# A change to a kernel

A Trainium2 kernel in Tile. Each change is traced through the code before it is run; then its result is given, and at the end why.

## The inputs

The reference program's inputs, by name, type and shape:

~~~text
x: float32 [128, 128, 256]
adj: float32 [128, 128, 128]
L0_gnn_w_se: float32 [3, 256]
L0_gnn_b_se: float32 [3]
L0_gnn_conv1_w: float32 [256, 256, 1]
L0_gnn_bn1_g: float32 [256]
L0_gnn_bn1_b: float32 [256]
L0_gnn_bn1_m: float32 [256]
L0_gnn_bn1_v: float32 [256]
L0_gnn_conv2_w: float32 [256, 256, 17]
L0_gnn_bn2_g: float32 [256]
L0_gnn_bn2_b: float32 [256]
L0_gnn_bn2_m: float32 [256]
L0_gnn_bn2_v: float32 [256]
L0_gnn_w_msg: float32 [256, 256]
L0_gnn_b_msg: float32 [256]
L0_gnn_w_ih: float32 [768, 512]
L0_gnn_b_ih: float32 [768]
L0_gnn_w_hh: float32 [768, 256]
L0_gnn_b_hh: float32 [768]
L1_gnn_W1: float32 [5, 256, 512]
L1_gnn_b1: float32 [5, 512]
L1_gnn_W2: float32 [5, 512, 256]
L1_gnn_b2: float32 [5, 256]
L1_gnn_fusion_w: float32 [5]
~~~

## The kernel

This version passes the check below.

~~~python
from contextlib import ExitStack
import concourse.bass as bass
import concourse.tile as tile
from concourse import mybir
from concourse.masks import make_identity
from concourse._compat import with_exitstack
F32 = mybir.dt.float32
AF = mybir.ActivationFunctionType
ALU = mybir.AluOpType
AX = mybir.AxisListType
P = 128
EPS = 1e-5
KW = 17
PAD = 8
BB = 4
HG = 64
OUTW = 64
LW = 80
NP_ = LW // 2
WCH = 64
NR = 2 * LW - P
PARTS = [32, 32, 32, 24, 8]
NN = 25
HID = 512
GROUPS = [
    (25, [(0, 25)]),
    (9, [(0, 9)]),
    (7, [(0, 1), (9, 6)]),
    (6, [(6, 3), (12, 3)]),
    (6, [(3, 3), (9, 3)]),
]
def _packs(size, s):
    k = -(-size * s // (P // s * s))
    b = [j * size // k for j in range(k + 1)]
    return [(b[j], b[j + 1] - b[j]) for j in range(k)]
def _chunks(size):
    out, n = [], 513
    for g, (s, _) in enumerate(GROUPS):
        for b0, nb in _packs(size, s):
            if n + nb * s > 512:
                out.append([])
                n = 0
            out[-1].append((g, b0, nb))
            n += nb * s
    return out
V_BN1, V_BN2, V_IH, V_HH, V_B1, V_B2 = 0, 8, 16, 22, 28, 48
NV = 58
STOP = object()
@with_exitstack
def gnn_kernel(ctx: ExitStack, tc: tile.TileContext, io, out: bass.AP):
    nc = tc.nc
    x, adjT = io["x"], io["adjT"]
    B, N, D = x.shape
    C = D // P
    NBLK = B // BB
    T = BB * N
    NBH = HG // BB
    NH = B // HG
    cst = ctx.enter_context(tc.tile_pool(name="cst", bufs=1))
    front = ExitStack()
    hc = front.enter_context(tc.tile_pool(name="hc", bufs=1))
    dram = ctx.enter_context(tc.tile_pool(name="dram", bufs=1, space=bass.MemoryType.DRAM))
    psum = ctx.enter_context(tc.tile_pool(name="psum", bufs=8, space=bass.MemoryType.PSUM))
    def bank():
        return psum.tile([P, 512], F32, tag="bank", name="bank")
    def row(name, n):
        return bass.AP(tensor=io[name].tensor, offset=io[name].offset, ap=[[0, P], [1, n]])
    gt = hc.tile([P, LW], F32)
    nc.sync.dma_start(gt, io["gt"])
    vec = cst.tile([P, NV], F32)
    nc.sync.dma_start(vec, io["vec"])
    fd = hc.tile([P, 2 * LW], F32)
    nc.sync.dma_start(fd, io["fd"])
    idm = cst.tile([P, N], F32)
    nc.sync.dma_start(idm, io["idm"])
    wc1 = hc.tile([P, C, D], F32)
    nc.sync.dma_start(wc1, io["wc1"].rearrange("(c p) o -> p c o", p=P))
    ident = cst.tile([P, P], F32)
    make_identity(nc, ident)
    mhalf = cst.tile([P, BB], F32)
    nc.gpsimd.memset(mhalf, -0.5)
    bn = cst.tile([P, 2, 2, C], F32)
    for j, v0 in enumerate((V_BN1, V_BN2)):
        g, b, m, v = (vec[:, v0 + 2 * q:v0 + 2 * q + 2] for q in range(4))
        sc, sh = bn[:, j, 0, :], bn[:, j, 1, :]
        ve = cst.tile([P, C], F32, name=f"bnve{j}")
        nc.vector.tensor_scalar(ve, v, EPS, None, op0=ALU.add)
        rs = cst.tile([P, C], F32, name=f"bnrs{j}")
        nc.gpsimd.tensor_tensor(rs, ve, mhalf[:, :C], op=ALU.pow)
        nc.vector.tensor_mul(sc, g, rs)
        nc.vector.tensor_mul(ve, m, sc)
        nc.vector.tensor_sub(sh, b, ve)
    sc2, sh2 = bn[:, 1, 0, :], bn[:, 1, 1, :]
    bnb = hc.tile([P, 2 * C, P], F32)
    nc.vector.tensor_copy(bnb, bn[:, 0].rearrange("p q c -> p (q c)")[:, :, None].to_broadcast([P, 2 * C, P]))
    psb = bank()
    for q in range(2 * C):
        nc.tensor.matmul(psb[:, q * P:(q + 1) * P], bnb[:, q, :], ident, start=True, stop=True)
    bnr = hc.tile([P, 2, D], F32)
    nc.scalar.copy(bnr.rearrange("p q d -> p (q d)"), psb)
    sh1 = bnr[:, 1, :]
    nc.vector.tensor_mul(wc1, wc1, bnr[:, 0:1, :].to_broadcast([P, C, D]))
    brz = cst.tile([P, 4], F32)
    nc.vector.tensor_add(brz, vec[:, V_IH:V_IH + 4], vec[:, V_HH:V_HH + 4])
    wms = cst.tile([P, C, D + 3], F32)
    bms = cst.tile([P, D + 3], F32)
    wih = cst.tile([P, 2 * C, 3 * D], F32)
    whh = cst.tile([P, C, 3 * D], F32)
    fw = cst.tile([P, 5], F32)
    def layernorm(wk, dst, src, n):
        st = wk.tile([P, BB, 6], F32, tag="st", name="st", bufs=2)
        mv = wk.tile([P, BB, 2], F32, tag="mv", name="mv", bufs=2)
        for b in range(BB):
            nc.vector.bn_stats(st[:n, b, :], src[:n, b, :])
            nc.vector.bn_aggr(mv[:n, b, :], st[:n, b, :])
        ve = wk.tile([P, BB], F32, tag="ve", name="ve", bufs=2)
        nc.vector.tensor_scalar(ve[:n], mv[:n, :, 1], EPS, None, op0=ALU.add)
        rs = wk.tile([P, BB], F32, tag="rs", name="rs", bufs=2)
        nc.gpsimd.tensor_tensor(rs[:n], ve[:n], mhalf[:n, :BB], op=ALU.pow)
        for b in range(BB):
            nc.vector.tensor_scalar(dst[:n, b, :], src[:n, b, :], mv[:n, b, 0:1], rs[:n, b:b + 1],
                                    op0=ALU.subtract, op1=ALU.mult)
    htd = [dram.tile([P, C, T], F32, tag=f"ht{i}", name=f"htd{i}") for i in range(NBLK)]
    vd = dram.tile([C, D // WCH, P, LW, WCH], F32, tag="vd", name="vd")
    yd = [dram.tile([HG, 2, LW, D], F32, tag=f"yd{h}", name=f"yd{h}") for h in range(NH)]
    def weight_spectra(pool, c, q):
        w2 = pool.tile([P, WCH // 4, P], F32, tag="w2", name="w2", bufs=2)
        nc.sync.dma_start(w2, io["w2t"][:, c, q])
        sp = pool.tile([P, LW, WCH], F32, tag="sp", name="sp", bufs=2)
        for t in range(WCH // 16):
            ps = [bank() for _ in range(4)]
            for j in range(4):
                for r in range(4):
                    nc.tensor.matmul(ps[r][:, j * LW:(j + 1) * LW], w2[32 * r:32 * r + KW, 4 * t + j, :],
                                     gt[32 * r:32 * r + KW, :], start=True, stop=True)
            for r in range(4):
                o0 = t * 16 + 4 * r
                dst, s = sp[:, :, o0:o0 + 4], ps[r][:, :4 * LW].rearrange("p (j d) -> p d j", j=4)
                if r % 2:
                    nc.vector.tensor_copy(dst, s)
                else:
                    nc.scalar.copy(dst, s)
            yield
        nc.sync.dma_start(vd[c, q], sp)
    def head(wk, X, i):
        ln = wk.tile([P, BB, D], F32, tag="ln", name="ln", bufs=3)
        nc.sync.dma_start(ln, x[i * BB:(i + 1) * BB].rearrange("b n d -> n b d"))
        layernorm(wk, ln, ln, P)
        ht = wk.tile([P, C, T], F32, tag="ht", name="ht", bufs=2)
        for c in range(C):
            ps = bank()
            for b in range(BB):
                nc.tensor.transpose(ps[:, b * N:(b + 1) * N], ln[:, b, c * P:(c + 1) * P], ident)
            nc.scalar.activation(ht[:, c, :], ps, AF.Relu)
        nc.scalar.dma_start(htd[i], ht)
        h1 = wk.tile([P, BB, D], F32, tag="h1", name="h1", bufs=2)
        for h in range(BB // 2):
            ps = bank()
            pv = ps.rearrange("p (b d) -> p b d", b=2)
            for bb in range(2):
                b = 2 * h + bb
                for c in range(C):
                    nc.tensor.matmul(pv[:, bb, :], ht[:, c, b * N:(b + 1) * N], wc1[:, c, :],
                                     start=c == 0, stop=c == C - 1)
            hv = h1[:, 2 * h:2 * h + 2, :]
            nc.vector.tensor_tensor(hv, pv, sh1[:, None, :].to_broadcast([P, 2, D]), op=ALU.add)
            nc.scalar.activation(hv, hv, AF.Relu)
        yield
        g0 = (i * BB) % HG
        for c in range(C):
            xv = X[:, c].rearrange("p a k (w g) -> p (a k) w g", w=2)
            for h in range(BB // 2):
                ps = bank()
                for bb in range(2):
                    nc.tensor.matmul(ps[:, bb * 2 * LW:(bb + 1) * 2 * LW], h1[:, 2 * h + bb, c * P:(c + 1) * P], fd,
                                     start=True, stop=True)
                s = ps[:, :4 * LW].rearrange("p (g w d) -> p d w g", g=2, w=2)
                dst = xv[:, :, :, g0 + 2 * h:g0 + 2 * h + 2]
                for w in range(2):
                    if h:
                        nc.vector.tensor_copy(dst[:, :, w], s[:, :, w])
                    else:
                        nc.scalar.copy(dst[:, :, w], s[:, :, w])
        yield
    def heads(wk, X, h, between=None):
        todo = None
        for i in range(h * NBH, (h + 1) * NBH):
            nxt = head(wk, X, i)
            next(nxt)
            if between:
                between()
            if todo:
                next(todo)
            todo = nxt
        next(todo)
    def spectral(bp, X, h):
        for p0 in range(0, NP_, 4):
            ys = bp.tile([P, 4, 2, D], F32, tag="ys", name="ys", bufs=2)
            for p in range(p0, p0 + 4):
                if p % 2 == 0:
                    v = bp.tile([P, C, D // WCH, 4, WCH], F32, tag="v", name="v", bufs=3)
                    for c in range(C):
                        nc.sync.dma_start(v[:, c], vd[c, :, :, 2 * p:2 * p + 4, :].rearrange("q i d o -> i q d o"))
                vr, vi = v[:, :, :, 2 * (p % 2), :], v[:, :, :, 2 * (p % 2) + 1, :]
                a, d = X[:, :, p, 0, :], X[:, :, p, 1, :]
                y = ys[:, p - p0]
                ps = bank()
                if p == 0:
                    for k, (u, w) in enumerate(((a, vr), (d, vi))):
                        for c in range(C):
                            nc.tensor.matmul(ps[:, k * D:(k + 1) * D], u[:, c], w[:, c], start=c == 0, stop=c == C - 1)
                    nc.scalar.copy(y.rearrange("p k o -> p (k o)"), ps)
                    continue
                s = bp.tile([P, C, P], F32, tag="s", name="s", bufs=2)
                nc.vector.scalar_tensor_tensor(s, a, -2.0, d, op0=ALU.mult, op1=ALU.subtract)
                vs = bp.tile([P, C, D // WCH, WCH], F32, tag="vs", name="vs", bufs=3)
                nc.gpsimd.tensor_tensor(vs, vr, vi, op=ALU.add)
                p1 = bank()
                for c in range(C):
                    nc.tensor.matmul(p1[:, :D], a[:, c], vs[:, c], start=c == 0, stop=c == C - 1)
                k1 = bp.tile([P, D], F32, tag="k1", name="k1", bufs=2)
                nc.scalar.copy(k1, p1[:, :D])
                for k, (u, w) in enumerate(((s, vi), (d, vr))):
                    for c in range(C):
                        nc.tensor.matmul(ps[:, k * D:(k + 1) * D], u[:, c], w[:, c], start=c == 0, stop=c == C - 1)
                nc.vector.tensor_tensor(y, ps.rearrange("p (k o) -> p k o", k=2),
                                        k1[:, None, :].to_broadcast([P, 2, D]), op=ALU.add)
            for w in range(2):
                nc.scalar.dma_start(yd[h][:, w, 2 * p0:2 * p0 + 8, :].rearrange("g d o -> g (d o)"),
                                    ys[w * HG:(w + 1) * HG].rearrange("p a k o -> p (a k o)"))
    sw = [cst.tile([P, n, 3, P], F32, name=f"sw{k}") for k, n in enumerate((3, 3, 2))]
    def gate_blocks(k):
        w, c0 = (whh, 0) if k == 2 else (wih, 2 * k)
        v = w[:, c0:c0 + 2, :].rearrange("p c (g q m) -> p c g q m", g=3, q=2)[:, :, :2 if k == 2 else 3]
        return v[:, 0, :, 0], v[:, 1, :, 0], v[:, 0, :, 1], v[:, 1, :, 1]
    def gate_weights():
        tt = nc.gpsimd.tensor_tensor
        for k in range(3):
            a11, a12, a21, a22 = gate_blocks(k)
            s2, s3, s4 = (sw[k][:, :, j] for j in range(3))
            tt(s3, a11, a21, op=ALU.subtract)
            tt(a21, a21, a22, op=ALU.add)
            tt(s2, a21, a11, op=ALU.subtract)
            tt(s4, a12, s2, op=ALU.subtract)
    with front as es:
        xp = es.enter_context(tc.tile_pool(name="xp", bufs=1))
        hk = es.enter_context(tc.tile_pool(name="hk", bufs=1))
        X = xp.tile([P, C, NP_, 2, P], F32)
        with ExitStack() as ws:
            wp = ws.enter_context(tc.tile_pool(name="wp", bufs=1))
            spectra = [weight_spectra(wp, c, q) for c in range(C) for q in range(D // WCH)]
            def some_spectra():
                for _ in range(4):
                    while spectra and next(spectra[0], STOP) is STOP:
                        spectra.pop(0)
            heads(hk, X, 0, some_spectra)
            while spectra:
                some_spectra()
        bp = es.enter_context(tc.tile_pool(name="bp", bufs=1))
        nc.sync.dma_start(wms, io["wms"].rearrange("(c p) o -> p c o", p=P))
        nc.sync.dma_start(bms, row("bms", D + 3))
        nc.sync.dma_start(fw, row("fw", 5))
        nc.sync.dma_start(wih, io["wih"].rearrange("(c p) o -> p c o", p=P))
        nc.sync.dma_start(whh, io["whh"].rearrange("(c p) o -> p c o", p=P))
        spectral(bp, X, 0)
        gate_weights()
        for h in range(1, NH):
            heads(hk, X, h)
            spectral(bp, X, h)
    wk = ctx.enter_context(tc.tile_pool(name="wk", bufs=1))
    l1 = ctx.enter_context(tc.tile_pool(name="l1", bufs=2))
    loaded, hts = {}, {}
    def load(i):
        h, g0 = divmod(i * BB, HG)
        ht = wk.tile([P, C, T], F32, tag="ht", name="ht", bufs=3)
        nc.sync.dma_start(ht, htd[i])
        at = wk.tile([P, BB, N], F32, tag="at", name="at", bufs=2)
        nc.sync.dma_start(at, adjT[i * BB:(i + 1) * BB].rearrange("b m n -> m b n"))
        y = yd[h].rearrange("g w d o -> g (w d) o")[g0:g0 + BB]
        ym = wk.tile([P, BB, D], F32, tag="ym", name="ym", bufs=2)
        nc.sync.dma_start(ym, y[:, :P, :].rearrange("g r o -> r g o"))
        yr = wk.tile([P, D], F32, tag="yr", name="yr", bufs=2)
        for b in range(BB):
            nc.sync.dma_start(yr[b * NR:(b + 1) * NR, :], y[b, P:, :])
        loaded[i] = at, ym, yr
        hts[i] = ht
    idr = wk.tile([P, T], F32)
    nc.sync.dma_start(idr, io["idr"])
    lr = wk.tile([P, 2, BB, 32], F32)
    nc.gpsimd.memset(lr, 0.0)
    nc.gpsimd.memset(lr[:, 0, :, 3:4], -1.0)
    nc.gpsimd.memset(lr[:, 1, :, 4:5], 1.0)
    fmx = cst.tile([P, 1], F32)
    nc.vector.reduce_max(fmx, fw, axis=AX.X)
    fsb = cst.tile([P, 5], F32)
    nc.vector.tensor_scalar(fsb, fw, fmx, None, op0=ALU.subtract)
    fex = cst.tile([P, 5], F32)
    nc.scalar.activation(fex, fsb, AF.Exp)
    fsm = cst.tile([P, 1], F32)
    nc.vector.reduce_sum(fsm, fex, axis=AX.X)
    frc = cst.tile([P, 1], F32)
    nc.vector.reciprocal(frc, fsm)
    nw = cst.tile([P, 5], F32)
    nc.vector.tensor_scalar(nw, fex, frc, None, op0=ALU.mult)
    nb2 = cst.tile([P, 5, C], F32)
    nc.vector.tensor_mul(nb2, vec[:, V_B2:V_B2 + 5 * C].rearrange("p (g c) -> p g c", c=C),
                         nw[:, :, None].to_broadcast([P, 5, C]))
    bmask = {}
    for s in [s for s, _ in GROUPS] + [32]:
        if s in bmask:
            continue
        nb = P // s
        bm = cst.tile([P, nb], F32, name=f"bm{s}")
        nc.gpsimd.memset(bm, 1.0)
        nc.gpsimd.affine_select(out=bm, in_=bm, compare_op=ALU.is_ge, fill=0.0, base=0,
                                pattern=[[-s, nb]], channel_multiplier=1)
        nc.gpsimd.affine_select(out=bm, in_=bm, compare_op=ALU.is_ge, fill=0.0, base=s - 1,
                                pattern=[[s, nb]], channel_multiplier=-1)
        bmask[s] = bm
    A_s, xcs, xns, ts, msgs, outs, lrs, xts = ({} for _ in range(8))
    def conv_out(i):
        ht = hts[i]
        _, ym, yr = loaded[i]
        xc = wk.tile([P, C, T], F32, tag="xc", name="xc", bufs=2)
        for o in range(C):
            ps = bank()
            nc.tensor.matmul(ps, yr[:, o * P:(o + 1) * P], idr, start=True, stop=False)
            for b in range(BB):
                nc.tensor.matmul(ps[:, b * N:(b + 1) * N], ym[:, b, o * P:(o + 1) * P], idm,
                                 start=False, stop=b == BB - 1)
            u = wk.tile([P, T], F32, tag="el", name="u", bufs=2)
            nc.vector.scalar_tensor_tensor(u, ps, sc2[:, o:o + 1], ht[:, o, :], op0=ALU.mult, op1=ALU.add)
            nc.scalar.activation(xc[:, o, :], u, AF.Relu, bias=sh2[:, o:o + 1])
            yield
        xcs[i] = xc
    def messages(i):
        ht = hts[i]
        msg = wk.tile([P, BB, D], F32, tag="msg", name="msg", bufs=1)
        for b in range(BB):
            ps = bank()
            for c in range(C):
                nc.tensor.matmul(ps[:, :D + 3], ht[:, c, b * N:(b + 1) * N], wms[:, c, :], start=c == 0, stop=c == C - 1)
            nc.vector.tensor_tensor(msg[:, b, :], ps[:, :D], bms[:, :D], op=ALU.add)
            nc.vector.tensor_tensor(lr[:, 1, b, 0:3], ps[:, D:D + 3], bms[:, D:], op=ALU.add)
            if b % 2:
                nc.scalar.activation(msg[:, b - 1:b + 1, :], msg[:, b - 1:b + 1, :], AF.Relu)
                if b == 1:
                    yield
        msgs[i] = msg
        sv = lr[:, 1, :, 0:3]
        nc.vector.tensor_scalar(lr[:, 0, :, 0:3], sv, 2.0, None, op0=ALU.mult)
        s2 = wk.tile([P, BB, 3], F32, tag="sse", name="sse", bufs=2)
        nc.vector.tensor_mul(s2, sv, sv)
        nc.vector.reduce_sum(lr[:, 1, :, 3:4], s2, axis=AX.X)
        nc.vector.tensor_scalar(lr[:, 0, :, 4:5], lr[:, 1, :, 3:4], -1.0, None, op0=ALU.mult)
        yield
    def edge_terms(i):
        ps = bank()
        for k in range(2):
            nc.tensor.transpose(ps[:, k * P:(k + 1) * P], lr[:, k].rearrange("p b r -> p (b r)"), ident)
        lt = wk.tile([P, P], F32, tag="lt", name="lt", bufs=2)
        nc.scalar.copy(lt, ps[:, :P])
        rt = wk.tile([P, BB, N], F32, tag="rt", name="rt", bufs=1)
        nc.vector.tensor_tensor(rt, ps[:, None, P:2 * P].to_broadcast([P, BB, N]),
                                bmask[32][:, :, None].to_broadcast([P, BB, N]), op=ALU.mult)
        lrs[i] = lt, rt
    def edges(i):
        at, _, _ = loaded.pop(i)
        lt, rt = lrs.pop(i)
        pd = bank()
        nc.tensor.matmul(pd, lt, rt.rearrange("p b n -> p (b n)"), start=True, stop=True)
        e = wk.tile([P, BB, N], F32, tag="e", name="e", bufs=1)
        nc.scalar.activation(e.rearrange("p b n -> p (b n)"), pd, AF.Exp)
        nc.vector.tensor_mul(e, e, at)
        A_s[i] = e
    def x_nmp(i):
        e, msg = A_s.pop(i), msgs.pop(i)
        xn = wk.tile([P, C, T], F32, tag="xn", name="xn", bufs=2)
        for c in range(C):
            ps = bank()
            for b in range(BB):
                nc.tensor.matmul(ps[:, b * N:(b + 1) * N], msg[:, b, c * P:(c + 1) * P], e[:, b, :],
                                 start=True, stop=True)
            if c:
                nc.vector.tensor_copy(xn[:, c, :], ps)
            else:
                nc.scalar.copy(xn[:, c, :], ps)
            yield
        xns[i] = xn
    H = T // 2
    def quarters(d):
        return d[:, 0, :H], d[:, 0, H:], d[:, 1, :H], d[:, 1, H:]
    def gate_inputs(i):
        tt = []
        for k, (d, eng) in enumerate(((xcs[i], nc.gpsimd), (xns[i], nc.vector), (hts[i], nc.gpsimd))):
            t = wk.tile([P, 4, H], F32, tag=f"t{k}", name=f"t{k}")
            b11, b12, b21, b22 = quarters(d)
            eng.tensor_tensor(t[:, 0], b12, b11, op=ALU.subtract)
            eng.tensor_tensor(t[:, 1], b22, t[:, 0], op=ALU.subtract)
            eng.tensor_tensor(t[:, 2], b22, b12, op=ALU.subtract)
            eng.tensor_tensor(t[:, 3], t[:, 1], b21, op=ALU.subtract)
            tt.append(t)
        ts[i] = tt
    def gates(i, between, nxt):
        ht, ins, tt = hts.pop(i), (xcs.pop(i), xns.pop(i)), ts.pop(i)
        ins = ins + (ht,)
        def small(name):
            return wk.tile([P, H], F32, tag=name, name=name, bufs=2)
        def unit(g, pairs, dst, order, hook=None):
            got = {}
            for j in order:
                ps = bank()[:, :H]
                for n, k in enumerate(pairs):
                    a11, a12, s1, a22 = (v[:, g] for v in gate_blocks(k))
                    s2, s3, s4 = (sw[k][:, g, m] for m in range(3))
                    b11, b12, b21, b22 = quarters(ins[k])
                    t1, t2, t3, t4 = (tt[k][:, m] for m in range(4))
                    w, d = ((a11, b11), (a12, b21), (s4, b22), (a22, t4), (s1, t1), (s2, t2), (s3, t3))[j - 1]
                    nc.tensor.matmul(ps, w, d, start=n == 0, stop=n == len(pairs) - 1)
                if j == 1:
                    got["m1"] = small("m1")
                    nc.scalar.copy(got["m1"], ps)
                elif j == 2:
                    nc.vector.tensor_tensor(dst[:, 0, :H], ps, got["m1"], op=ALU.add)
                elif j == 6:
                    got["u2"] = small("u2")
                    nc.vector.tensor_tensor(got["u2"], ps, got["m1"], op=ALU.add)
                elif j == 5:
                    got["m5"] = small("m5")
                    nc.scalar.copy(got["m5"], ps)
                    got["u4"] = small("u4")
                    nc.gpsimd.tensor_tensor(got["u4"], got["u2"], got["m5"], op=ALU.add)
                elif j == 3:
                    nc.vector.tensor_tensor(dst[:, 0, H:], ps, got["u4"], op=ALU.add)
                elif j == 7:
                    got["u3"] = small("u3")
                    nc.vector.tensor_tensor(got["u3"], ps, got["u2"], op=ALU.add)
                    nc.gpsimd.tensor_tensor(dst[:, 1, H:], got["u3"], got["m5"], op=ALU.add)
                else:
                    nc.vector.tensor_tensor(dst[:, 1, :H], got["u3"], ps, op=ALU.subtract)
                    if hook:
                        hook()
                count[0] += 1
                if count[0] % 2 == 0:
                    between()
        count = [0]
        o = wk.tile([P, C, T], F32, tag="o", name="o", bufs=2)
        r = o
        unit(0, (2, 0, 1), r, (1, 2, 6, 5, 3, 7, 4))
        for q in range(C):
            nc.scalar.activation(r[:, q, :], r[:, q, :], AF.Sigmoid, bias=brz[:, q:q + 1])
        phs = []
        for q in range(C):
            ps = bank()
            for c in range(C):
                col = 2 * D + q * P
                nc.tensor.matmul(ps, whh[:, c, col:col + P], ht[:, c, :], start=c == 0, stop=c == C - 1)
            phs.append(ps)
        between()
        for q in range(C):
            nc.vector.scalar_tensor_tensor(r[:, q, :], phs[q], vec[:, V_HH + 4 + q:V_HH + 5 + q], r[:, q, :],
                                           op0=ALU.add, op1=ALU.mult)
        nn = wk.tile([P, C, T], F32, tag="nn", name="nn", bufs=1)
        unit(2, (0, 1), nn, (1, 2, 6, 5, 3, 7, 4))
        for q in range(C):
            nc.vector.tensor_add(nn[:, q, :], nn[:, q, :], r[:, q, :])
            nc.scalar.activation(nn[:, q, :], nn[:, q, :], AF.Tanh, bias=vec[:, V_IH + 4 + q:V_IH + 5 + q])
        z = wk.tile([P, C, T], F32, tag="z", name="z", bufs=1)
        unit(1, (2, 0, 1), z, (1, 6, 5, 7, 4, 2, 3), nxt)
        for q in range(C):
            nc.vector.tensor_sub(o[:, q, :], ht[:, q, :], nn[:, q, :])
        for q in range(C):
            nc.scalar.activation(z[:, q, :], z[:, q, :], AF.Sigmoid, bias=brz[:, 2 + q:3 + q])
            nc.vector.tensor_mul(o[:, q, :], o[:, q, :], z[:, q, :])
            nc.vector.tensor_add(o[:, q, :], o[:, q, :], nn[:, q, :])
        outs[i] = o
    def back(i):
        xt, o = xts.pop(i), outs.pop(i)
        for h in range(BB // 2):
            ps = bank()
            pv = ps.rearrange("p (b d) -> p b d", b=2)
            for bb in range(2):
                b = 2 * h + bb
                for c in range(C):
                    nc.tensor.transpose(pv[:, bb, c * P:(c + 1) * P], o[:, c, b * N:(b + 1) * N], ident)
            nc.vector.tensor_add(xt[:, 2 * h:2 * h + 2, :], pv, xt[:, 2 * h:2 * h + 2, :])
        k, b0 = where[i]
        for g, (s, runs) in enumerate(GROUPS):
            at = 0
            dst = xg[k][g][b0 * s:(b0 + BB) * s, :].rearrange("(b m) d -> m b d", b=BB)
            for r0, rn in runs:
                nc.sync.dma_start(dst[at:at + rn], xt[r0:r0 + rn])
                at += rn
        nc.sync.dma_start(out[i * BB:(i + 1) * BB, NN:, :].rearrange("b n d -> n b d"), xt[NN:, :, :])
    xg = [[dram.tile([size * s, D], F32, tag=f"xg{k}_{g}", name=f"xg{k}_{g}") for g, (s, _) in enumerate(GROUPS)]
          for k, size in enumerate(PARTS)]
    first_of = [sum(PARTS[:k]) for k in range(len(PARTS) + 1)]
    where = [next((k, i * BB - first_of[k]) for k in range(len(PARTS)) if i * BB < first_of[k + 1])
             for i in range(NBLK)]
    def pack_load(k, g, b0, nb):
        s = GROUPS[g][0]
        n = nb * s
        adj = l1.tile([P, NN], F32, tag="adj", name="adj", bufs=6)
        r0 = (first_of[k] + b0) * s
        nc.sync.dma_start(adj[:n, :s], io[f"adj{g}"][r0:r0 + n, :])
        hg = l1.tile([P, D], F32, tag="hg", name="hg", bufs=6)
        nc.sync.dma_start(hg[:n], xg[k][g][b0 * s:b0 * s + n, :])
        return adj, hg
    def pack_rows(g, nb, adj, hg):
        s = GROUPS[g][0]
        n = nb * s
        deg = l1.tile([P, 5], F32, tag="deg", name="deg", bufs=4)
        st = l1.tile([P, 6], F32, tag="st", name="st", bufs=4)
        pw = l1.tile([P, 4], F32, tag="pw", name="pw", bufs=4)
        nc.vector.reduce_sum(deg[:n, 0:1], adj[:n, :s], axis=AX.X)
        nc.vector.tensor_scalar(deg[:n, 0:1], deg[:n, 0:1], 1.0, None, op0=ALU.add)
        nc.vector.tensor_scalar(deg[:n, 1:2], deg[:n, 0:1], 0.0, None, op0=ALU.is_equal)
        nc.vector.tensor_add(pw[:n, 0:1], deg[:n, 0:1], deg[:n, 1:2])
        nc.vector.bn_stats(st[:n], hg[:n])
        nc.vector.bn_aggr(deg[:n, 2:4], st[:n])
        nc.vector.tensor_scalar(pw[:n, 1:2], deg[:n, 3:4], EPS, None, op0=ALU.add)
        nc.gpsimd.tensor_tensor(pw[:n, 2:4], pw[:n, 0:2], mhalf[:n, 0:2], op=ALU.pow)
        dinv = deg[:n, 4:5]
        nc.vector.tensor_sub(dinv, pw[:n, 2:3], deg[:n, 1:2])
        nc.vector.tensor_scalar(hg[:n], hg[:n], deg[:n, 2:3], pw[:n, 3:4], op0=ALU.subtract, op1=ALU.mult)
        nc.scalar.activation(hg[:n], hg[:n], AF.Relu)
        bd = l1.tile([P, P], F32, tag="bd", name="bd", bufs=3)
        nc.vector.scalar_tensor_tensor(
            bd[:n, :n].rearrange("p (b m) -> p b m", b=nb), adj[:n, None, :s].to_broadcast([n, nb, s]), dinv,
            bmask[s][:n, :nb, None].to_broadcast([n, nb, s]), op0=ALU.mult, op1=ALU.mult)
        nc.vector.scalar_tensor_tensor(bd[:n, :n], ident[:n, :n], dinv, bd[:n, :n], op0=ALU.mult, op1=ALU.add)
        return hg, bd, dinv
    def pack_adj(n, hg, bd, dinv):
        pt = bank()
        nc.tensor.transpose(pt[:n, :n], bd[:n, :n], ident[:n, :n])
        nt = l1.tile([P, P], F32, tag="nt", name="nt", bufs=9)
        nc.vector.tensor_scalar(nt[:n, :n], pt[:n, :n], dinv, None, op0=ALU.mult)
        return hg, nt
    def layer1(k):
        size = PARTS[k]
        tag = "f" if size > 8 else f"f{size}"
        f = l1.tile([P, C, size if size <= 8 else max(PARTS), NN], F32, tag=tag, name=tag, bufs=1 if size > 8 else 2)
        chunks = _chunks(size)
        packs = [p for c in chunks for p in c]
        loads, rows, ready, late = {}, {}, {}, []
        w1s, w2s = {}, {}
        def weights(ws, name, key, bufs, shape, ahead):
            while len(ws) < min(len(GROUPS), ahead):
                g = len(ws)
                ws[g] = l1.tile(shape, F32, tag=name, name=name, bufs=bufs)
                nc.sync.dma_start(ws[g], io[key][g].rearrange("(c p) o -> p c o", p=P))
        def weights1(ahead):
            weights(w1s, "w1", "w1", 2, [P, C, HID], ahead)
        def weights2(ahead):
            weights(w2s, "w2", "w2", 3, [P, HID // P, D], ahead)
        def prepare(j):
            if 0 <= j + 5 < len(packs):
                loads[j + 5] = pack_load(k, *packs[j + 5])
            if 0 <= j + 3 < len(packs):
                g, _, nb = packs[j + 3]
                rows[j + 3] = pack_rows(g, nb, *loads.pop(j + 3))
            if 0 <= j + 1 < len(packs):
                g, _, nb = packs[j + 1]
                ready[j + 1] = pack_adj(nb * GROUPS[g][0], *rows.pop(j + 1))
        def last(g, b0, nb, s2, nt):
            s, runs = GROUPS[g]
            n = nb * s
            po = bank()
            for c in range(C):
                nc.tensor.matmul(po[:, c * P:c * P + n], s2[:n, c * P:(c + 1) * P], nt[:n, :n], start=True, stop=True)
            og = None if g == 0 else l1.tile([P, C, P], F32, tag="og", name="og", bufs=2)
            for c in range(C):
                dst = og[:, c, :n] if g else f[:, c, b0:b0 + nb, :].rearrange("p b m -> p (b m)")
                nc.scalar.activation(dst, po[:, c * P:c * P + n], AF.Relu, bias=nb2[:, g, c:c + 1], scale=nw[:, g:g + 1])
            if g:
                at = 0
                ov = og[:, :, :n].rearrange("p c (b m) -> p c b m", b=nb)
                for r0, rn in runs:
                    for c in range(C):
                        fv = f[:, c, b0:b0 + nb, r0:r0 + rn]
                        nc.vector.tensor_add(fv, fv, ov[:, c, :, at:at + rn])
                    at += rn
        for j in (-5, -4):
            prepare(j)
        weights1(1)
        weights2(1)
        for _ in range(8):
            yield
        for j in (-3, -2, -1):
            prepare(j)
            yield
        j = 0
        for chunk in chunks:
            ax = l1.tile([P, C, 512], F32, tag="ax", name="ax", bufs=2)
            work, segs, at = [], {}, 0
            for g, b0, nb in chunk:
                n = nb * GROUPS[g][0]
                prepare(j)
                hg, nt = ready.pop(j)
                j += 1
                ps = bank()
                for c in range(C):
                    nc.tensor.matmul(ps[:, c * P:c * P + n], hg[:n, c * P:(c + 1) * P], nt[:n, :n], start=True, stop=True)
                nc.vector.tensor_copy(ax[:, :, at:at + n], ps[:, :C * P].rearrange("p (c m) -> p c m", c=C)[:, :, :n])
                work.append((g, b0, nb, nt, at))
                segs[g] = (segs[g][0] if g in segs else at, at + n)
                at += n
                if late:
                    last(*late.pop(0))
                yield
            hh = l1.tile([P, HID // P, 512], F32, tag="hh", name="hh", bufs=1)
            for g, (m0, m1) in segs.items():
                weights1(g + 2)
                weights2(g + 2)
                m = m1 - m0
                per = 2 if m <= 256 else 1
                for q0 in range(0, HID // P, per):
                    ps = bank()
                    pv = ps.rearrange("p (q m) -> p q m", q=per)[:, :, :m]
                    for q in range(q0, q0 + per):
                        for c in range(C):
                            nc.tensor.matmul(pv[:, q - q0, :], w1s[g][:, c, q * P:(q + 1) * P], ax[:, c, m0:m1],
                                             start=c == 0, stop=c == C - 1)
                    for q in range(q0, q0 + per):
                        b1 = vec[:, V_B1 + 4 * g + q:V_B1 + 4 * g + q + 1]
                        if q % 2:
                            nc.vector.tensor_scalar(hh[:, q, m0:m1], pv[:, q - q0, :], b1, 0.0, op0=ALU.add, op1=ALU.max)
                        else:
                            nc.scalar.activation(hh[:, q, m0:m1], pv[:, q - q0, :], AF.Relu, bias=b1)
                    if late:
                        last(*late.pop(0))
                    yield
            for g, b0, nb, nt, at in work:
                n = nb * GROUPS[g][0]
                ps = bank()
                for q in range(HID // P):
                    nc.tensor.matmul(ps[:n, :D], hh[:, q, at:at + n], w2s[g][:, q, :], start=q == 0, stop=q == HID // P - 1)
                s2 = l1.tile([P, D], F32, tag="s2", name="s2", bufs=3)
                nc.scalar.copy(s2[:n, :], ps[:n, :D])
                if late:
                    last(*late.pop(0))
                late.append((g, b0, nb, s2, nt))
                yield
        while late:
            last(*late.pop(0))
            yield
        n = BB * NN
        for b0 in range(0, size, BB):
            x1 = l1.tile([P, D], F32, tag="x1", name="x1", bufs=3)
            nc.sync.dma_start(x1[:n], xg[k][0][b0 * NN:b0 * NN + n, :])
            ps = bank()
            for c in range(C):
                nc.tensor.transpose(ps[:n, c * P:(c + 1) * P], f[:, c, b0:b0 + BB, :].rearrange("p b m -> p (b m)"), ident)
            nc.vector.tensor_add(x1[:n], x1[:n], ps[:n, :D])
            for b in range(BB):
                nc.sync.dma_start(out[first_of[k] + b0 + b, :NN, :], x1[b * NN:(b + 1) * NN, :])
            yield
    def before_gates(i):
        yield from messages(i)
        inverse = conv_out(i)
        next(inverse)
        yield
        edge_terms(i)
        for _ in inverse:
            yield
        edges(i)
        yield
        yield from x_nmp(i)
    def after_gates(i):
        back(i)
        yield
    load(0)
    load(1)
    for _ in before_gates(0):
        pass
    gate_inputs(0)
    layer1s = []
    for i in range(NBLK):
        first = []
        if i + 1 < NBLK:
            first.append(before_gates(i + 1))
        if i:
            first.append(after_gates(i - 1))
        def step():
            for q, k in ((first, 1), (layer1s, 2 if i * BB > first_of[-3] else 1)):
                for _ in range(k):
                    while q and next(q[0], STOP) is STOP:
                        q.pop(0)
        if i + 2 < NBLK:
            load(i + 2)
        xts[i] = wk.tile([P, BB, D], F32, tag="xt", name="xt", bufs=2)
        nc.sync.dma_start(xts[i], x[i * BB:(i + 1) * BB].rearrange("b n d -> n b d"))
        def nxt():
            while first:
                step()
            if i + 1 < NBLK:
                gate_inputs(i + 1)
        gates(i, step, nxt)
        for k in range(len(PARTS)):
            if i * BB == first_of[k + 1]:
                layer1s.append(layer1(k))
    for _ in after_gates(NBLK - 1):
        pass
    layer1s.append(layer1(len(PARTS) - 1))
    next(layer1s[-1])
    while layer1s:
        step()
def _spectral_constants():
    import numpy as np
    f = np.arange(1, NP_)
    def rows(t):
        t = np.asarray(t)
        c = np.cos(2 * np.pi * np.outer(np.arange(NP_ + 1), t) / LW)
        s = np.sin(2 * np.pi * np.outer(np.arange(NP_ + 1), t) / LW)
        return c, s
    gt = np.zeros((P, NP_, 2))
    fd = np.zeros((P, 2, NP_, 2))
    inv = np.zeros((2, NP_, 2, P))
    c, s = rows(np.arange(KW))
    for r in range(4):
        k = slice(32 * r, 32 * r + KW)
        gt[k, 0, 0], gt[k, 0, 1] = c[0], c[NP_]
        gt[k, 1:, 0], gt[k, 1:, 1] = c[f].T, s[f].T
    for w in range(2):
        n0, n1 = max(0, w * OUTW - PAD), min(P, w * OUTW + OUTW + PAD)
        c, s = rows(np.arange(n0, n1) - (w * OUTW - PAD))
        fd[n0:n1, w, 0, 0], fd[n0:n1, w, 0, 1] = c[0], c[NP_]
        fd[n0:n1, w, 1:, 0], fd[n0:n1, w, 1:, 1] = c[f].T, (-s[f] - c[f]).T
        c, s = rows(np.arange(OUTW))
        n = slice(w * OUTW, (w + 1) * OUTW)
        inv[w, 0, 0, n], inv[w, 0, 1, n] = c[0] / LW, c[NP_] / LW
        inv[w, 1:, 0, n], inv[w, 1:, 1, n] = 2 * c[f] / LW, -2 * s[f] / LW
    inv = inv.reshape(2 * LW, P)
    idr = np.zeros((BB, NR, BB, P))
    for b in range(BB):
        idr[b, :, b] = inv[P:]
    d = {"gt": gt.reshape(P, LW), "fd": fd.reshape(P, 2 * LW), "idm": inv[:P], "idr": idr.reshape(P, BB * P)}
    return {k: np.ascontiguousarray(v, dtype=np.float32) for k, v in d.items()}
def _lay_out(a):
    import numpy as np
    cc = np.ascontiguousarray
    def cols(v):
        return v.reshape(-1, P).T
    w = {k[7:]: v for k, v in a.items() if k.startswith("L0_gnn_")}
    l = {k[7:]: v for k, v in a.items() if k.startswith("L1_gnn_")}
    d = {"x": cc(a["x"]), "adjT": cc(a["adj"].transpose(0, 2, 1))}
    d["vec"] = cc(np.concatenate(
        [cols(w[f"bn{j}_{q}"]) for j in (1, 2) for q in "gbmv"]
        + [cols(w["b_ih"]), cols(w["b_hh"]), cols(l["b1"]), cols(l["b2"])], axis=1))
    d["wc1"] = cc(w["conv1_w"][:, :, 0].T)
    w2 = w["conv2_w"].reshape(-1, WCH // 16, 4, 4, 2, P, KW).transpose(2, 6, 4, 0, 1, 3, 5)
    d["w2t"] = np.zeros((4, 32) + w2.shape[2:], np.float32)
    d["w2t"][:, :KW] = w2
    d["w2t"] = d["w2t"].reshape(P, 2, -1, WCH // 4, P)
    d.update(_spectral_constants())
    d["wms"] = cc(np.concatenate([w["w_msg"], w["w_se"]]).T)
    d["bms"] = cc(np.concatenate([w["b_msg"], w["b_se"]]))
    d["wih"] = cc(w["w_ih"].T)
    d["whh"] = cc(w["w_hh"].T)
    d["w1"] = cc(l["W1"])
    d["w2"] = cc(l["W2"])
    d["fw"] = cc(l["fusion_w"])
    for g, (s, runs) in enumerate(GROUPS):
        idx = [r0 + j for r0, rn in runs for j in range(rn)]
        d[f"adj{g}"] = cc(a["adj"][:, idx][:, :, idx].reshape(-1, s))
    return d
def kernel(**inputs):
    import numpy as np
    import concourse.bacc as bacc
    from concourse.bass_utils import run_bass_kernel_spmd
    data = _lay_out({k: np.asarray(v) for k, v in inputs.items()})
    nc = bacc.Bacc("TRN2", target_bir_lowering=False, num_devices=1)
    arrays, io = {}, {}
    for name, a in data.items():
        arrays[f"in_{name}_dram"] = a
        io[name] = nc.dram_tensor(f"in_{name}_dram", a.shape, mybir.dt.from_np(a.dtype), kind="ExternalInput").ap()
    out = nc.dram_tensor("out_0_dram", data["x"].shape, F32, kind="ExternalOutput").ap()
    with tile.TileContext(nc) as tc:
        gnn_kernel(tc, io, out)
    r = run_bass_kernel_spmd(nc, [arrays], core_ids=[0])
    return r.results[0]["out_0_dram"]
~~~

## The check

Each version is built for the chip and then run in the instruction-level simulator with its race detector on. The run must end, and the outputs must be finite and agree with the reference within bounds. A version can fail by a data race, a semaphore race, a deadlock, NaN or inf, wrong values, a read of memory that it has not written, or a refusal by the build. The simulator fills memory that was never written with NaN and refuses most reads of bytes that still belong to an earlier tile. Tile gives a tile its slot at its first write; tiles of one tag take their slots in the order in which the code first writes them, while other ready work may be reordered; a deadlock over slots is found when the kernel is built.

## Change 1, to the kernel above

~~~diff
--- before.py
+++ after.py
@@ -19,7 +19,7 @@
 NP_ = LW // 2
 WCH = 64
 NR = 2 * LW - P
-PARTS = [32, 32, 32, 24, 8]
+PARTS = [32, 32, 32, 16, 8, 8]
 NN = 25
 HID = 512
 GROUPS = [
@@ -440,10 +440,7 @@
                     nc.vector.tensor_tensor(dst[:, 1, :H], got["u3"], ps, op=ALU.subtract)
                     if hook:
                         hook()
-                count[0] += 1
-                if count[0] % 2 == 0:
-                    between()
-        count = [0]
+                between()
         o = wk.tile([P, C, T], F32, tag="o", name="o", bufs=2)
         r = o
         unit(0, (2, 0, 1), r, (1, 2, 6, 5, 3, 7, 4))
@@ -582,15 +579,18 @@
                     at += rn
         for j in (-5, -4):
             prepare(j)
-        weights1(1)
-        weights2(1)
+        yield
+        weights1(2)
+        weights2(3)
         for _ in range(8):
             yield
         for j in (-3, -2, -1):
             prepare(j)
             yield
+        ends = {g: n + 1 for n, (g, _, _) in enumerate(packs)}
         j = 0
         for chunk in chunks:
+            j0 = j
             ax = l1.tile([P, C, 512], F32, tag="ax", name="ax", bufs=2)
             work, segs, at = [], {}, 0
             for g, b0, nb in chunk:
@@ -607,11 +607,9 @@
                 at += n
                 if late:
                     last(*late.pop(0))
-                yield
+                yield j + 5 >= len(packs)
             hh = l1.tile([P, HID // P, 512], F32, tag="hh", name="hh", bufs=1)
             for g, (m0, m1) in segs.items():
-                weights1(g + 2)
-                weights2(g + 2)
                 m = m1 - m0
                 per = 2 if m <= 256 else 1
                 for q0 in range(0, HID // P, per):
@@ -629,8 +627,10 @@
                             nc.scalar.activation(hh[:, q, m0:m1], pv[:, q - q0, :], AF.Relu, bias=b1)
                     if late:
                         last(*late.pop(0))
+                    if q0 + per == HID // P and j >= ends[g]:
+                        weights1(g + 3)
                     yield
-            for g, b0, nb, nt, at in work:
+            for m, (g, b0, nb, nt, at) in enumerate(work):
                 n = nb * GROUPS[g][0]
                 ps = bank()
                 for q in range(HID // P):
@@ -640,6 +640,8 @@
                 if late:
                     last(*late.pop(0))
                 late.append((g, b0, nb, s2, nt))
+                if j0 + m + 1 == ends[g]:
+                    weights2(g + 4)
                 yield
         while late:
             last(*late.pop(0))
@@ -655,52 +657,57 @@
             for b in range(BB):
                 nc.sync.dma_start(out[first_of[k] + b0 + b, :NN, :], x1[b * NN:(b + 1) * NN, :])
             yield
-    def before_gates(i):
-        yield from messages(i)
-        inverse = conv_out(i)
-        next(inverse)
-        yield
-        edge_terms(i)
-        for _ in inverse:
-            yield
-        edges(i)
-        yield
-        yield from x_nmp(i)
-    def after_gates(i):
-        back(i)
-        yield
+    def beside_gates(i):
+        if i < NBLK:
+            yield from messages(i)
+            inverse = conv_out(i)
+            next(inverse)
+            yield
+            edge_terms(i)
+            yield
+            for _ in inverse:
+                yield
+            edges(i)
+            yield
+        if i > 1:
+            back(i - 2)
+            yield
+        if i < NBLK:
+            yield from x_nmp(i)
     load(0)
     load(1)
-    for _ in before_gates(0):
+    for _ in beside_gates(0):
         pass
     gate_inputs(0)
     layer1s = []
     for i in range(NBLK):
-        first = []
-        if i + 1 < NBLK:
-            first.append(before_gates(i + 1))
-        if i:
-            first.append(after_gates(i - 1))
+        first = beside_gates(i + 1)
+        turn = [0]
         def step():
-            for q, k in ((first, 1), (layer1s, 2 if i * BB > first_of[-3] else 1)):
-                for _ in range(k):
-                    while q and next(q[0], STOP) is STOP:
-                        q.pop(0)
+            turn[0] += 1
+            if turn[0] % 2 and next(first, STOP) is not STOP:
+                return
+            while layer1s and next(layer1s[0], STOP) is STOP:
+                layer1s.pop(0)
         if i + 2 < NBLK:
             load(i + 2)
         xts[i] = wk.tile([P, BB, D], F32, tag="xt", name="xt", bufs=2)
         nc.sync.dma_start(xts[i], x[i * BB:(i + 1) * BB].rearrange("b n d -> n b d"))
         def nxt():
-            while first:
-                step()
+            for _ in first:
+                pass
             if i + 1 < NBLK:
                 gate_inputs(i + 1)
         gates(i, step, nxt)
         for k in range(len(PARTS)):
             if i * BB == first_of[k + 1]:
                 layer1s.append(layer1(k))
-    for _ in after_gates(NBLK - 1):
-        pass
+    back(NBLK - 1)
+    while len(layer1s) > 1:
+        step()
+    for loaded_all in layer1s[0]:
+        if loaded_all:
+            break
     layer1s.append(layer1(len(PARTS) - 1))
     next(layer1s[-1])
     while layer1s:
~~~

### Trace

1. Hunks in order.
   - `PARTS` becomes six parts. It touches `xg`, `first_of`, `where`, the `f`/`f8` tags and the chunking.
   - `unit` calls `between()` after every product, and `count` goes.
   - The `layer1` prologue gains a `yield` before the weights and loads `weights1(2)`, `weights2(3)`. Tags `w1` (2 slots), `w2` (3 slots).
   - `ends` and `j0` are new names.
   - The pack-phase `yield` carries a bool.
   - Per-group weight calls move behind the last use: `weights1(g + 3)` in the hh loop, `weights2(g + 4)` in the work loop, which now enumerates `m`.
   - `before_gates`/`after_gates` merge into `beside_gates`, with `back(i - 2)` before `x_nmp(i)`.
   - `step` alternates between the two streams, `nxt` drains `first`, and the tail after the loop is rewritten.

2. `PARTS`. The sum is 32·3+16+8+8 = 128, as before (32·3+24+8), so `first_of` = 0, 32, 64, 96, 112, 120, 128. Every size is a multiple of `BB`, so `where` never splits a block over two parts, and `xg[k][g][b0*s:(b0+BB)*s]` stays in bounds. Tag `f` keeps shape 32×25 through `max(PARTS)`. Tag `f8` already had `bufs=2` with the same shape, so no space is added. Two size-8 parts take exactly two slots.

3. Chunks by hand.
   - Size 32: group 0 has packs of 4,5,4,5,4,5,5 graphs. The chunks are 450, 440, 422 and 384 columns, 4 packs each, 16 packs.
   - Size 16: 4×100+72 = 472 (5 packs), then 72+112+96+96 = 376 (4 packs).
   - Size 8: 100+100+72+56+48+48 = 424, one chunk of 6 packs.
   - All fit the 512 columns of `ax` and `hh`. Live `nt` is at most about 6 or 7 of 9 slots.

4. Is each `w1s[g]` loaded before use, and is a slot free? At start w1[0] and w1[1] fill both slots. `if q0 + per == HID // P and j >= ends[g]` fires at q0=3 (per 1) or q0=2 (per 2), after the last matmuls on group g. `j` counts packs through the current chunk, so it is indeed g's last segment.
   - Size 32: `ends` = 7, 10, 12, 14, 16. Chunk 1 has j=4, so nothing is loaded. Chunk 2 (j=8) ends g0 and loads w1[2]. Chunk 3 (j=12) ends g1 and loads w1[3], then ends g2 and loads w1[4]. Chunk 4 uses 3 and 4.
   - Size 8: j=6 throughout; g=0 loads 2, g=1 loads 3, g=2 loads 4.
   Each new tile waits only on readers already emitted, so no slot cycle arises.

5. Same question for `w2`. Tiles 0, 1, 2 fill three slots. `if j0 + m + 1 == ends[g]` holds on g's last pack, after its `w2s[g]` matmuls; `weights2(g + 4)` adds index g+3 into g's slot. Size 32, chunk 2: j0=4, m=2 gives 7 = ends[0], loading w2[3]; chunk 3: j0=8, m=1 gives 10, loading w2[4]. First use of w2[3] is chunk 4. `last` reads `s2` and `nt`, never `w2`. The reused name `m` is reassigned before each use. The weight question is settled.

6. `between()` rate. There are 7+1+7+7 = 22 calls. `beside_gates` yields 2+1+1+1+1+1+2 = 9 times. Steps 1,3,...,17 use them, step 19 meets STOP and falls through to layer1, and the hook comes after call 19. `for _ in first: pass` guarantees completion anyway. Are banks held over `between()`? Only the two `phs` banks are, as before; `ps` in `unit` is evacuated before the call, and each generator evacuates its banks before yielding. Eight banks suffice.

7. Order inside `beside_gates`. `next(inverse)` does o=0, `edge_terms` follows `messages`, and the loop finishes o=1 and sets `xcs[i]`. `edges` pops `loaded` after `conv_out` has read it. `x_nmp` pops `A_s` and `msgs`; `back` touches neither. Single-slot `msg`, `e`, `rt`: each earlier tile's reader was emitted in the previous round. `gate_inputs(i + 1)` follows complete `xcs`, `xns`, and comes when remaining products 2 and 3 use no `t`.

8. Which round runs `back`? In loop i, `beside_gates(i + 1)` runs `back(i - 1)`; i=0 skips it, i=1 runs `back(0)`, i=31 runs `back(30)`, and the tail runs `back(NBLK - 1)`. `xt` and `o` have two slots: tile i+1 needs tile i−1 released, which round i did. Part k is appended when i·4 = first_of[k+1], for example i=28 with `back(27)` emitted, i=30 with `back(29)`. So `xg` is always written before it is read.

9. Could `layer1s[0]` be missing in the tail, or the `f` slot be shared by two live parts? Yields per size-32 part: 12+16+18+16+1+8 = 71. A full round gives 13 turns, so 8 rounds give 104. Part 2 starts in round 25 and by round 30 has had 78 turns; part 3 (49 yields) then has 7, plus about 21 in round 31, and is unfinished. Part 4 waits in the list. `while len(layer1s) > 1: step()` ends part 3 and advances part 4 once. `first` is exhausted, so every `step` reaches layer1. The list has one element and no `IndexError` arises.

10. The `for ... break` on part 4 leaves the generator alive, since the list refers to it. The other yields give None. The first true value is after pack 0: j=1, 1+5 ≥ 6. By then `prepare(0)` has loaded pack 5. No later load of part 4 can queue behind part 5's loads.

11. Slots at that point: `hg` holds packs 0..5, all six. Part 5 before its first `yield` loads two more. The first takes pack 0's slot (matmuls emitted). The second needs pack 1's slot, whose reading matmuls come later in the code. Is that a slot deadlock? Those matmuls need `nt` of pack 1, made by `prepare(0)`, and a bank. Packs 2..5 are loaded, and `rows` and `pack_adj` draw on `deg`, `st`, `pw`, `bd`, `nt`, none allocated by part 5 yet. Other ready work may pass the blocked DMA, and no later `hg` tile is required to free pack 1. `adj` 0..3 have all their readers emitted. Weights now sit after that first yield, so part 5 cannot hold `w1` or `w2` slots while part 4 needs its prefetches. That closes the cycle question.

12. Weighing. No new engine operand appears, arithmetic is unchanged, and space is unchanged. The riskiest new access is part 5's second `hg` load over pack 1's slot; `yield j + 5 >= len(packs)` closes it. The forecast is that the version passes, with a small residual chance of a slot deadlock in the build.

Verdict before the run: it passes the check (chance of passing: 90 in 100).

### Result

The version passed the check. It also gave the right result on a Trainium2 chip.

## Why change 1 passed

A near version deadlocked:

~~~text
DeadlockException: Deadlock detected!
Tile w2_16502 (needed by I-16503, InstDMACopy from kernel.py::548) is waiting for a slot of tag 'w2' (without tag= or offset=, a tile's tag is its name) of pool 'l1' (bufs=3); all of that tag's slots are held by w2_16386, w2_16388, w2_16390.
Tile w1_16593 (needed by I-16594, InstDMACopy from kernel.py::548) is waiting for a slot of tag 'w1' (without tag= or offset=, a tile's tag is its name) of pool 'l1' (bufs=2); all of that tag's slots are held by w1_16498, w1_16500.
[cut]
~~~

From that version to this one:

~~~diff
--- before.py
+++ after.py
@@ -580,4 +580,5 @@
         for j in (-5, -4):
             prepare(j)
+        yield
         weights1(2)
         weights2(3)
~~~

The place where this could most easily have broken is the tail: `next(layer1s[-1])` starts the last part while part 4 is only past its pack 0. The added `yield` before `weights1(2)` and `weights2(3)` stops the last part after two `prepare` calls. The later `step` calls advance only `layer1s[0]`, so the last part takes no `w1` or `w2` slot until part 4 has ended.

The near version lacks that line, so the last part's weight loads are written in the code ahead of part 4's later ones. The message fits: the waiting `w2_16502`, numbered just after `w1_16498` and `w1_16500`, is likely the last part's first `w2` tile. The holders `w2_16386`, `w2_16388` and `w2_16390` are likely part 4's. The waiting `w1_16593` is likely part 4's w1[2], and the last part holds both `w1` slots. Part 4 releases a `w2` slot only in its work loop, after the `hh` loop that needs w1[2]. The last part releases its `w1` slots only after its own `hh` matmuls, whose `bank` tiles come in the code after part 4's. That closes the circle.

The deciding rule, that tiles of one tag are first written in code order, comes from the stated check. The tags, slot counts and order come from the code.

The trace in hindsight. The forecast was right. Step 11 decided it: "Weights now sit after that first yield, so part 5 cannot hold `w1` or `w2` slots", which is what the near version's message shows. Step 10 is false where it says "No later load of part 4 can queue behind part 5's loads". Part 4 still loads w1[2] to w1[4], w2[3], w2[4] and its `x1` tiles on `nc.sync` afterwards; only its `adj` and `hg` loads are finished. The recounts hold: 16, 9 and 6 packs, 22 calls, 9 yields, 71 and 49 yields. Step 12 names the second `hg` load as riskiest, though the weight slots were the closer danger. The pass settles the doubt over that `hg` slot in the build.

To carry over. When one generator is started before another that shares its pool tags has finished, list each tag that both still allocate. Check that the early one takes no slot that it can release only after the unfinished one goes on, of a tag whose next tile the unfinished one needs before it can release its own, unless slots are to spare.
